# A change to a kernel

A Trainium2 kernel in raw Bass. Each change is traced through the code before it is run; then its result is given, and at the end why.

## The inputs

From the reference program:

~~~python
kernel_name = 'mk_seq_preln_d1_jaxref_r8_90a8a0'
~~~

The reference program's inputs, by name, type and shape:

~~~text
L0_attn_hidden_states: float32 [4, 512, 512]
L0_attn_Wq: float32 [4096, 512]
L0_attn_Wk: float32 [1024, 512]
L0_attn_Wv: float32 [1024, 512]
L0_attn_Wo: float32 [512, 4096]
L0_attn_Wg: float32 [4096, 512]
L0_attn_Win: float32 [32, 512]
L0_attn_dt_bias: float32 [32]
L0_attn_A_log_bias: float32 [32]
L0_attn_gnorm_w: float32 [128]
L0_ffn_W: float32 [512, 512]
L0_ffn_b: float32 [512]
L0_ffn_Wq: float32 [256, 512]
L0_ffn_Wk: float32 [256, 512]
L0_ffn_A: float32 [8, 16, 512]
L0_ffn_Bm: float32 [8, 512, 16]
~~~

## The kernel

This version passes the check below. Parts that the changes do not touch are left out, as marked.

~~~python
from contextlib import ExitStack
import numpy as np
import concourse.bass as bass
from concourse import mybir
ALU = mybir.AluOpType
ACT = mybir.ActivationFunctionType
AX = mybir.AxisListType
F32 = mybir.dt.float32
F32R = mybir.dt.float32r
P = 128
B, L, HID = 4, 512, 512
H, KVH, D = 32, 8, 128
C = 128
BL = 32
TB = C // BL
HG = H // KVH
NC = L // C
KT = HID // P
NT = B * NC
GW = HG * D
# ... lines 21 to 27 stand in the diff
LEAST_DT = 2.0 ** -60
def wait_ge(engine, sem, count):
# ... lines 30 to 40 stand in the diff
    for i, (lhs, rhs) in enumerate(pairs):
        if half and i == len(pairs) // 2:
            wait_ge(pe, *half)
        for j, (a, e) in enumerate(((0, 0), (1, 0), (0, 1))):
            mm = pe.matmul(out, lhs[a], rhs[e], start=(i == 0 and j == 0), stop=(i == len(pairs) - 1 and j == 2))
    return mm
def x_parts(keep, b, kt, t):
    return keep["shared"][:, b * KT + kt, 0, t], keep["shared"][:, b * KT + kt, 1, t]
def project(pe, keep, w, w0, b, into):
    return wide(pe, into[:, :, :].rearrange("p h t -> p (h t)"),
                [((w[0][:, kt, w0:w0 + D], w[1][:, kt, w0:w0 + D]), x_parts(keep, b, kt, slice(0, L))) for kt in range(KT)])
def rotate(dve, keep, bank, s):
    half, x = D // 2, bank[:, :, :].rearrange("p h t -> p (h t)")
    rope_a, rope_b, sin = keep["rope_a"], keep["rope_b"], keep["sin"]
    dve.tensor_tensor(rope_a[:, s, :], x, keep["cos"][:, :], ALU.mult)
    dve.tensor_tensor(rope_b[0:half, s, :], x[half:D, :], sin[0:half, :], ALU.mult)
    dve.tensor_tensor(rope_b[half:D, s, :], x[0:half, :], sin[half:D, :], ALU.mult).then_inc(keep["rope_terms"], 1)
def add_rope(pool, keep, n, b, r):
    s = (b + r) % 2
    pool.wait_ge(keep["rope_terms"], ROPED * n + r + 1)
# ... lines 61 to 68 stand in the diff
            return ctx.enter_context(nc.sbuf_tensor(name, shape, dt))
        def pb(name, shape):
            return ctx.enter_context(nc.psum_tensor(name, shape, F32))
        def sem(name):
            return ctx.enter_context(nc.semaphore(name))
        xin = sb("n_xin", [P, NT, HID])
# ... lines 75 to 79 left out
        xn = sb("n_xn", [P, NORM_SLOTS, HID])
        xt = sb("n_xt", [P, NORM_SLOTS, KT, P])
        win = sb("n_win", [P, KT, H])
# ... lines 83 to 99 stand in the diff
        pre_set, ex_set, u1_set, df_set, rc_set, ln_set, log_set = (sem(f"n_{n}_set") for n in (
            "pre", "ex", "u1", "df", "rc", "ln", "log"))
        gg_set, G_set, wexp_set, eg_set = sem("n_gg_set"), sem("n_G_set"), sem("n_wexp_set"), sem("n_eg_set")
        dt_set, dt_up_set, ln_dt_set, ln_dt_min = sem("n_dt_set"), sem("n_dt_up_set"), sem("n_ln_dt_set"), sem("n_ln_dt_min")
        row_set = [sem(f"n_row_set{k}") for k in range(TAB)]
        tabs_done, tabs_saved, g_out = sem("n_tabs_done"), sem("n_tabs_saved"), sem("n_g_out")
        block = ctx.enter_context(nc.Block())
# ... lines 107 to 140 stand in the diff
                pool.wait_ge(w_hi, j + 1)
                pool.tensor_tensor(dst(w[1], i), part(w_raw, i), dst(w[0], i).bitcast(F32), ALU.subtract).then_inc(w_lo, 1)
            pool.memset(ident[:, :], 0.0).then_inc(const_set, 1)
# ... lines 144 to 148 left out
            for b in range(B):
                c0, c1 = b * NC, (b + 1) * NC
                pool.wait_ge(mv_set, c1)
# ... lines 152 to 167 stand in the diff
            def statistics(b):
# ... lines 169 to 176 left out
            def normalise(i):
# ... lines 178 to 181 left out
                dve.tensor_scalar(xn[:, i % NORM_SLOTS, :], xin[:, i, :], mv[:, i, 0:1], rstd[:, i:i + 1],
                                  ALU.subtract, ALU.mult).then_inc(xn_set, 1)
            def low_part(i):
# ... lines 185 to 195 stand in the diff
                for i in range(b * NC, (b + 1) * NC):
                    if i % NC == 2 and b + 1 < B:
                        statistics(b + 1)
# ... lines 199 to 215 stand in the diff
            dve.wait_ge(df_set, 2)
            dve.wait_ge(log_set, 1)
            dve.tensor_tensor(ln[:, :], ln[:, :], df[:, :], ALU.subtract).then_inc(ln_set, 1)
# ... lines 219 to 225 left out
            for c in range(NC):
                at = slice(c * C, (c + 1) * C)
                scan = dve.tensor_tensor_scan(G[:, at], ones[:, :], gg[:, at], 0.0, ALU.mult, ALU.add)
            scan.then_inc(G_set, 1)
            dve.wait_ge(G_set, 1)
# ... lines 231 to 241 stand in the diff
                act.wait_ge(xt_done, i + 1)
                act.activation(x_part(0, i), pt[i % 2][:, :, :], ACT.Copy)
                if i >= NORM_SLOTS:
                    act.wait_ge(dt_done, i - NORM_SLOTS + 1)
                    act.wait_ge(lo_set, i - NORM_SLOTS + 1)
                act.activation(xt[:, i % NORM_SLOTS, :, :], pt[i % 2][:, :, :], ACT.Copy).then_inc(xt_saved, 1)
# ... lines 248 to 292 stand in the diff
                    pe.wait_ge(xt_saved, i - 1)
                for k in range(KT):
                    t = pe.transpose(pt[i % 2][:, k, :], xn[:, i % NORM_SLOTS, k * P:(k + 1) * P], ident[:, :])
# ... lines 296 to 301 stand in the diff
                                  start=(k == 0), stop=(k == KT - 1))
# ... lines 303 to 333 stand in the diff
        def sb(name, shape, dt=F32):
            return ctx.enter_context(nc.sbuf_tensor(name, shape, dt))
        def pb(name):
# ... lines 337 to 347 stand in the diff
        e_row = sb("e_row", [P, 2, HG, C])
        probs = sb("probs", [P, 2, HG, C])
        q_part = [sb(f"q_{e}", [P, HG, C], F32R) for e in ("hi", "lo")]
        k_part = [sb(f"k_{e}", [P, L], F32R) for e in ("hi", "lo")]
# ... lines 352 to 363 left out
        p_proj = [pb(f"p_proj{i}") for i in range(3)]
        p_y = [pb(f"p_y{i}") for i in range(2)]
        p_score, p_cst = (pb(n) for n in ("p_score", "p_cst"))
        p_tok = keep["p_tok"]
# ... lines 368 to 390 stand in the diff
        def unit(n, at):
            return UNITS * n + (at if ahead(n) else GATE_UNIT.index(at))
        def bank(n, b, at):
            return p_proj[BANKS[at] if ahead(n) else LAST_BANKS[GATE_UNIT.index(at)]]
# ... lines 395 to 403 left out
        def has_last(n):
            return not (isinstance(n, int) and n == 0)
        def more(n, c, by):
# ... lines 407 to 418 stand in the diff
                return table[c, b, bass.ds(g, 1)].rearrange("a h t -> a (h t)").to_broadcast([P, HG * C])
            def load_g(g, b, c):
                sp.dma_start(g_row[:, c % 2].rearrange("p h t -> p (h t)"), rows_of(g_dram, g, b, c)).then_inc(g_in[c % 2], 16)
            def load_e(g, b, c):
# ... lines 423 to 428 stand in the diff
                sp.dma_start(keep["gn"][:, :], io["gnorm_w"].rearrange("(p a) -> p a", a=1)).then_inc(keep["gn_in"], 16)
            def step(g, b, n):
                if not ahead(n):
                    for s in range(2):
                        sp.wait_ge(z_out[s], 16 * TB * (n - 2))
# ... lines 434 to 439 stand in the diff
                        sp.wait_ge(decay_set, m + 1)
# ... lines 441 to 455 left out
                    if not ahead(n):
                        for k in (SLOTS + 2 * c, SLOTS + 2 * c + 1):
# ... lines 458 to 465 stand in the diff
                            load_half("wq_t", g + 1, 2)
# ... lines 467 to 479 left out
        def _(pe):
# ... lines 481 to 488 stand in the diff
            def bank_free(n, b, at):
# ... lines 490 to 506 left out
            def next_unit(g, b, n, at):
                if not ahead(n):
                    return
# ... lines 510 to 532 stand in the diff
                if c == 0:
# ... lines 534 to 536 left out
                at = slice(c * C, (c + 1) * C)
                wide(pe, p_score[:, :, :], [([w[:, at] for w in k_part], [w[:, :, :] for w in q_part])]).then_inc(score_done, 1)
# ... lines 539 to 552 stand in the diff
                pe.wait_ge(probs_set, m + 1)
# ... lines 554 to 578 stand in the diff
                    chunk_state(n, c)
# ... lines 580 to 586 stand in the diff
                gates(g, b, n, 3)
# ... lines 588 to 605 stand in the diff
                    lo = dve.tensor_tensor(dst(wq[1], i), part(w_raw, i), dst(wq[0], i).bitcast(F32), ALU.subtract)
                lo.then_inc(q_split, 1)
# ... lines 608 to 673 left out
            def step(g, b, n):
# ... lines 675 to 683 left out
                rotate_next(g, b, n, K_UNIT, 0)
# ... lines 685 to 691 stand in the diff
                    q_low(n, b, c + 1)
                    make_z(n, c - 1)
                    opening_lows(n, (2 * c, 2 * c + 1))
                    rotate_next(g, b, n, Q_UNIT[c - 1], c)
# ... lines 696 to 703 stand in the diff
                make_z(n, 2)
# ... lines 705 to 716 left out
            make_z(LAST, 3)
# ... lines 718 to 726 stand in the diff
# ... lines 727 to 749 left out
            def squares(n, c):
                act.wait_ge(y_done, NC * n + c + 1)
                wait_ge(act, squares_set, NC * n + c)
                for h in range(HG):
# ... lines 754 to 777 stand in the diff
                    for k in pieces:
                        opening_high(act, keep, k)
            def step(g, b, n):
# ... lines 781 to 784 left out
# ... lines 785 to 791 stand in the diff
                for c in (1, 2):
# ... lines 793 to 800 stand in the diff
                if ahead(n):
# ... lines 802 to 804 left out
# ... lines 805 to 814 stand in the diff
                        act.wait_ge(unit_done, unit(n, Q_UNIT[3]) + 1)
# ... lines 816 to 821 left out
        def _(pool):
# ... lines 823 to 825 left out
            def row_landed(n, c):
                pool.wait_ge(g_in[c % 2], 16 * (2 * n + c // 2 + 1))
# ... lines 828 to 839 stand in the diff
# ... lines 840 to 844 left out
            def first():
# ... lines 846 to 849 left out
# ... lines 850 to 865 stand in the diff
# ... lines 866 to 887 left out
QA = E * DK + E * R // 2
# ... lines 889 to 954 left out
def heads(pe, keep, out, s, j, slot, opening=False, some=range(HP)):
# ... lines 956 to 965 left out
def output_stage(nc, io, keep):
    ident, raw_in, z_out, hi_set, lo_set, heads_done, z_hi, z_lo = (keep[k] for k in (
        "ident", "raw_in", "z_out", "hi_set", "lo_set", "heads_done", "z_hi", "z_lo"))
    tokens = keep["tokens"]
    SCALE = 1.0 / float(np.sqrt(np.float32(DK)))
    with ExitStack() as ctx:
        def sb(name, shape, dt=F32):
            return ctx.enter_context(nc.sbuf_tensor(name, shape, dt))
        def pb(name, shape=(P, HID)):
            return ctx.enter_context(nc.psum_tensor(name, list(shape), F32))
        def sem(name):
            return ctx.enter_context(nc.semaphore(name))
# ... lines 978 to 983 left out
        xt_part = [sb(f"xt_{n}", [P, KT, P], F32R) for n in ("hi", "lo")]
# ... lines 985 to 991 left out
        xn = sb("xn", [P, HID])
# ... lines 993 to 995 left out
        small_in = sem("small_in")
# ... lines 997 to 1000 left out
        xt_done, qk_done, keys_saved, prod_set, sc_set, mx_set, nmx_set, ew_set = (sem(s) for s in (
            "xt_done", "qk_done", "keys_saved", "prod_set", "sc_set", "mx_set", "nmx_set", "ew_set"))
# ... lines 1003 to 1024 left out
        def ahead(i):
            same = [(i + 1, j) for j in range(1, NP)] if has_before(i) and has_ahead(i, 1) else []
            return same + ([(i + 2, 0)] if has_ahead(i, 2) else [])
        @block.sync
        def _(sp):
            def load_x(b, u):
                sp.dma_start(tokens[:, u % 2, :], rows(io["x"], b, u)).then_inc(x_in[u % 2], 16)
# ... lines 1032 to 1250 left out
def build(nc, io):
    with ExitStack() as ctx:
        def sb(stack, name, shape, dt=F32):
# ... lines 1254 to 1259 stand in the diff
                "shared": sb(ctx, "shared", [P, H // 2, 2, HID], F32R),
                "gn": sb(ctx, "gn", [P, 1]),
                "p_tok": ctx.enter_context(nc.psum_tensor("p_tok", [P, HG, P], F32))}
        assert B * KT == H // 2 and L == HID
        keep["wq"] = [sb(ctx, f"wq_{part_}", [P, KT, GW], F32R) for part_ in ("hi", "lo")]
# ... lines 1265 to 1271 stand in the diff
        keep["z_hi"], keep["z_lo"] = (
            [w[:, :, :].rearrange("p k n -> p (k n)")[:, s * HP * P:(s + 1) * HP * P].rearrange("p (h t) -> p h t", h=HP)
             for s in range(2)] for w in keep["wq"])
        with ExitStack() as inner:
            keep["tab"] = sb(inner, "tab", [P, NC, TAB, B * H])
            keep["cos"] = sb(inner, "cos", [P, L])
            keep["sin"] = sb(inner, "sin", [P, L])
# ... lines 1279 to 1287 stand in the diff
        output_stage(nc, io, keep)
def rope_tables():
    inv = (1.0 / np.float32(10000.0) ** (np.arange(0, D, 2, dtype=np.float32) / np.float32(D))).astype(np.float32)
    ang = np.arange(L, dtype=np.float32)[:, None] * inv
    cos, sin = np.cos(ang).T, np.sin(ang).T
    return (np.ascontiguousarray(np.concatenate([cos, cos]), np.float32),
            np.ascontiguousarray(np.concatenate([-sin, sin]), np.float32))
def kernel(**inputs):
# ... lines 1296 to 1300 left out
    cos, sin = rope_tables()
    t = _np.ascontiguousarray
    by_group = lambda w, n: t(w.reshape(KVH, n, HID).transpose(0, 2, 1))
    arrays = {
# ... lines 1305 to 1307 left out
        "A_log_bias": t(a["L0_attn_A_log_bias"]),
# ... lines 1309 to 1315 stand in the diff
        "wqa_t": t(_np.concatenate([a["L0_ffn_Wq"].T, a["L0_ffn_A"][:E // 2].reshape(E * R // 2, HID).T,
# ... lines 1317 to 1322 left out
    io = {k: nc.dram_tensor(f"in_{k}", v.shape, _mybir.dt.from_np(v.dtype), kind="ExternalInput").ap()
          for k, v in arrays.items()}
# ... lines 1325 to 1328 left out
~~~

## The check

Each version is built for the chip and then run in the instruction-level simulator with its race detector on. The run must end, and the outputs must be finite and agree with the reference within bounds. A version can fail by a data race, a semaphore race, a deadlock, NaN or inf, wrong values, a read of memory that it has not written, or a refusal by the build. The simulator fills memory that was never written with NaN and refuses most reads of bytes that still belong to an earlier tile.

## Change 1, to the kernel above

~~~diff
--- before.py
+++ after.py
@@ -21,7 +21,7 @@
 EPS = 1e-5
 E, DK, R = 8, 32, 16
 NORM_SLOTS = 3
-UNITS = 10
+UNITS = 9
 ROPED = 1 + HG
 TAB = 2
 T_BIAS, T_W = range(TAB)
@@ -30,11 +30,12 @@
     if not isinstance(count, int) or count > 0:
         engine.wait_ge(sem, count)
 def part(w_raw, i):
-    return w_raw[i][:, :].rearrange("p (k n) -> p k n", k=KT if i == 0 else KT // 2)
+    return w_raw[0][:, 0:KT * D].rearrange("p (k n) -> p k n", k=KT) if i == 0 else (
+        w_raw[i][:, :].rearrange("p (k n) -> p k n", k=KT // 2))
 def dst(w, i):
     return w[:, :, :] if i == 0 else w[:, (i - 1) * 2:i * 2, :]
-def kv_piece(io, g):
-    return io["wkv_t"][bass.ds(g, 1)].rearrange("a (k p) n -> p (a k) n", p=P)
+def k_piece(io, g):
+    return io["wk_t"][bass.ds(g, 1)].rearrange("a (k p) n -> p (a k) n", p=P)
 def half_piece(w, g, i):
     return w[bass.ds(g, 1), (i - 1) * 2 * P:i * 2 * P].rearrange("a (k p) n -> p (a k) n", p=P)
 def wide(pe, out, pairs, half=None):
@@ -61,8 +62,9 @@
     out = keep["k"][:, b % 2, :] if r == 0 else keep["q"][b % 2][:, r - 1, :]
     pool.tensor_tensor(out, keep["rope_a"][:, s, :], keep["rope_b"][:, s, :], ALU.add).then_inc(keep["roped"], 1)
 def norm_stage(nc, io, keep):
-    shared, tab, ident, g_dram, e_dram, w_raw, wkv, wq, wg = (keep[k] for k in (
-        "shared", "tab", "ident", "g_dram", "e_dram", "w_raw", "wkv", "wq", "wg"))
+    shared, tab, ident, g_dram, e_dram, w_raw, wk, wq, wg = (keep[k] for k in (
+        "shared", "tab", "ident", "g_dram", "e_dram", "w_raw", "wk", "wq", "wg"))
+    v_dram, v_out, v_tok = keep["v_dram"], keep["v_out"], keep["v_tok"]
     assert B * H == P
     with ExitStack() as ctx:
         def sb(name, shape, dt=F32):
@@ -83,17 +85,22 @@
         hcol = sb("n_hcol", [P, 3])
         ones = sb("n_ones", [P, C])
         pre, ab, ex, u1, ln, df, rc, gg, G, wexp, dt, dt_up, ln_dt, eg = (xin[:, i, :] for i in range(14))
-        rows = sb("n_rows", [P, TAB, L])
+        rows = [ab, u1]
+        wv = [wg, [sb(f"n_wv_{part_}", [P, KT, GW], F32R) for part_ in ("hi", "lo")]]
+        v_rows = [xin[:, i, :] for i in (14, 15)] + [xn[:, i, :] for i in range(2)]
         pt = [pb(f"n_pt{i}", [P, KT, P]) for i in range(2)]
         pdt = pb("n_pdt", [P, L])
-        ptab = [pb(f"n_ptab{k}", [P, NC, P]) for k in range(TAB)]
+        ptab = pb("n_ptab", [P, NC, P])
         p_proj = [pb(f"n_p_proj{i}", [P, HG, P]) for i in range(2)]
+        pv = [keep["p_tok"][:, :, :].rearrange("p h t -> p (h t)"), pb("n_pv1", [P, L])]
         x_in = [sem(f"n_x_in{b}") for b in range(B)]
         x_first = sem("n_x_first")
-        small_in = sem("n_small_in")
-        kv_in, q_in, g_in, trig_in = sem("n_kv_in"), sem("n_q_in"), sem("n_g_in"), sem("n_trig_in")
-        unit_done, rope_terms, roped, v_set = sem("n_unit_done"), keep["rope_terms"], keep["roped"], keep["v_set"]
-        w_hi, w_lo = sem("n_w_hi"), sem("n_w_lo")
+        small_in, win_in = sem("n_small_in"), sem("n_win_in")
+        k_in, q_in, g_in, trig_in = sem("n_k_in"), sem("n_q_in"), sem("n_g_in"), sem("n_trig_in")
+        wv_in = [sem(f"n_wv_in{i}") for i in range(2)]
+        unit_done, rope_terms, roped = sem("n_unit_done"), keep["rope_terms"], keep["roped"]
+        v_done, v_set = sem("n_v_done"), sem("n_v_set")
+        w_hi, w_lo, wv_lo = sem("n_w_hi"), sem("n_w_lo"), sem("n_wv_lo")
         const_set, acol_set = sem("n_const_set"), sem("n_acol_set")
         stats_set, mv_set, var_set, rstd_set, xn_set = (sem(f"n_{n}_set") for n in ("stats", "mv", "var", "rstd", "xn"))
         xt_done, xt_saved, lo_set, dt_done = sem("n_xt_done"), sem("n_xt_saved"), sem("n_lo_set"), sem("n_dt_done")
@@ -107,34 +114,64 @@
         def x_part(e, i):
             b, c = i // NC, i % NC
             return shared[:, b * KT:(b + 1) * KT, e, c * P:(c + 1) * P]
+        TABLES = 4
+        V_LAG, TABLES_AT = 3, 9
+        def v_place(v):
+            if v >= 2 * NT - 2:
+                return (keep["k"][:, 1, :], v_tok[:, 1, :, :].rearrange("p c d -> p (c d)"))[v - (2 * NT - 2)]
+            return xin[:, v, :] if v < NT - 2 else v_rows[v % 4]
+        early_out, place_out = sem("n_early_out"), [sem(f"n_place_out{i}") for i in range(4)]
+        def v_count(v):
+            return early_out if v < NT - 2 else place_out[v % 4] if v < 2 * NT - 2 else v_out
         @block.sync
         def _(sp):
             def load_x(b):
                 sp.dma_start(xin[:, b * NC:(b + 1) * NC, :],
                              io["x"][b * L:(b + 1) * L, :].rearrange("(c p) n -> p c n", p=P)).then_inc(x_in[b], 16)
+            def store_v(v):
+                half, i = v // NT, v % NT
+                sp.wait_ge(v_set, v + 1)
+                sp.dma_start(v_dram[half * HG:(half + 1) * HG, i].rearrange("g s d -> s g d"),
+                             v_place(v).rearrange("p (g d) -> p g d", g=HG)).then_inc(v_count(v), 16)
             sp.dma_start(xin[:, 0:2, :], io["x"][0:2 * P, :].rearrange("(c p) n -> p c n", p=P)).then_inc(x_first, 16)
             sp.dma_start(xin[:, 2:NC, :], io["x"][2 * P:L, :].rearrange("(c p) n -> p c n", p=P)).then_inc(x_in[0], 16)
-            sp.dma_start(win[:, :, :], io["win_t"].rearrange("(k p) h -> p k h", p=P)).then_inc(small_in, 16)
+            for i in (1, 2):
+                sp.dma_start(part(w_raw, i), half_piece(io["wv_t"], 0, i)).then_inc(wv_in[0], 16)
+            sp.dma_start(win[:, :, :], io["win_t"].rearrange("(k p) h -> p k h", p=P)).then_inc(win_in, 16)
             load_x(1)
+            load_x(2)
+            load_x(3)
             for b in range(B):
                 at = slice(b * H, (b + 1) * H)
                 sp.dma_start(hcol[at, 0:1], io["dt_bias"].rearrange("(h a) -> h a", a=1)).then_inc(small_in, 16)
                 sp.dma_start(hcol[at, 1:2], io["A_log_bias"].rearrange("(h a) -> h a", a=1)).then_inc(small_in, 16)
-            load_x(2)
-            sp.dma_start(part(w_raw, 0), kv_piece(io, 0)).then_inc(kv_in, 16)
-            load_x(3)
+            sp.dma_start(part(w_raw, 0), k_piece(io, 0)).then_inc(k_in, 16)
+            sp.dma_start(keep["cos"][:, :], io["cos_t"]).then_inc(trig_in, 16)
+            sp.dma_start(keep["sin"][:, :], io["sin_t"]).then_inc(trig_in, 16)
+            sp.wait_ge(wv_lo, 2)
+            for i in (1, 2):
+                sp.dma_start(part(w_raw, i), half_piece(io["wv_t"], 1, i)).then_inc(wv_in[1], 16)
+            for v in range(8):
+                store_v(v)
+            sp.wait_ge(w_lo, 2)
             for i in (1, 2):
                 sp.dma_start(part(w_raw, i), half_piece(io["wq_t"], 0, i)).then_inc(q_in, 16)
-            sp.dma_start(keep["cos"][:, :], io["cos_t"]).then_inc(trig_in, 16)
-            sp.dma_start(keep["sin"][:, :], io["sin_t"]).then_inc(trig_in, 16)
-            sp.wait_ge(w_lo, 3)
+            for v in range(8, NT):
+                store_v(v)
+            sp.wait_ge(w_lo, 5)
             for i in (1, 2):
                 sp.dma_start(part(w_raw, i), half_piece(io["wg_t"], 0, i)).then_inc(g_in, 16)
+            for v in range(NT, NT + TABLES):
+                store_v(v)
             sp.wait_ge(G_set, 1)
             sp.dma_start(g_dram.rearrange("c b g h t -> (b g h) c t"), G[:, :].rearrange("h (c t) -> h c t", t=C)).then_inc(g_out, 16)
             sp.wait_ge(eg_set, 1)
             sp.dma_start(e_dram.rearrange("c b g h t -> (b g h) c t"), eg[:, :].rearrange("h (c t) -> h c t", t=C)).then_inc(g_out, 16)
+            for v in range(NT + TABLES, 2 * NT):
+                store_v(v)
             sp.wait_ge(g_out, 32)
+            for i in range(4):
+                sp.wait_ge(place_out[i], 16 * NT // 4)
         @block.gpsimd
         def _(pool):
             def w_low(j, w, i):
@@ -152,16 +189,15 @@
                 pool.tensor_scalar(var[:, c0:c1], mv[:, c0:c1, 1], EPS, None, ALU.add).then_inc(var_set, 1)
                 pool.wait_ge(var_set, b + 1)
                 pool.tensor_tensor(rstd[:, c0:c1], var[:, c0:c1], mhalf[:, c0:c1], ALU.pow).then_inc(rstd_set, 1)
-                if b == 1:
-                    w_low(0, wkv, 0)
-            w_low(1, wq, 1)
-            w_low(2, wq, 2)
+            w_low(2, wv[1], 1)
+            w_low(3, wv[1], 2)
+            w_low(4, wk, 0)
+            w_low(5, wq, 1)
+            w_low(6, wq, 2)
             add_rope(pool, keep, 0, 0, 0)
-            add_rope(pool, keep, 0, 0, 1)
-            w_low(3, wg, 1)
-            add_rope(pool, keep, 0, 0, 2)
-            w_low(4, wg, 2)
-            for r in range(3, ROPED):
+            w_low(7, wg, 1)
+            w_low(8, wg, 2)
+            for r in range(1, ROPED):
                 add_rope(pool, keep, 0, 0, r)
         @block.vector
         def _(dve):
@@ -185,11 +221,10 @@
                 dve.wait_ge(xt_saved, i + 1)
                 dve.tensor_tensor(x_part(1, i), xt[:, i % NORM_SLOTS], x_part(0, i).bitcast(F32), ALU.subtract).then_inc(lo_set, 1)
             def rotate_tile(r):
-                unit = r if r == 0 else r + 1
-                dve.wait_ge(unit_done, unit + 1)
+                dve.wait_ge(unit_done, r + 1)
                 if r >= 2:
                     dve.wait_ge(roped, r - 1)
-                rotate(dve, keep, p_proj[unit % 2], r % 2)
+                rotate(dve, keep, p_proj[r % 2], r % 2)
             dve.wait_ge(const_set, 3)
             statistics(0)
             for b in range(B):
@@ -199,17 +234,17 @@
                     normalise(i)
                     if i >= 2:
                         low_part(i - 2)
-                    if i == 11:
-                        dve.wait_ge(trig_in, 32)
-                        rotate_tile(0)
+                    if i == V_LAG:
+                        for h in (1, 2):
+                            dve.wait_ge(w_hi, h)
+                            dve.tensor_tensor(dst(wv[0][1], h), part(w_raw, h), dst(wv[0][0], h).bitcast(F32),
+                                              ALU.subtract).then_inc(wv_lo, 1)
             low_part(NT - 2)
             low_part(NT - 1)
             dve.wait_ge(ex_set, 1)
             dve.tensor_scalar(u1[:, :], ex[:, :], 1.0, None, ALU.add).then_inc(u1_set, 1)
             dve.wait_ge(u1_set, 1)
             dve.scalar_tensor_tensor(df[:, :], u1[:, :], -1.0, ex[:, :], ALU.add, ALU.subtract).then_inc(df_set, 1)
-            rotate_tile(1)
-            rotate_tile(2)
             dve.wait_ge(df_set, 1)
             dve.wait_ge(rc_set, 1)
             dve.tensor_tensor(df[:, :], df[:, :], rc[:, :], ALU.mult).then_inc(df_set, 1)
@@ -231,11 +266,12 @@
             dve.wait_ge(ln_dt_set, 1)
             dve.tensor_tensor(ln_dt[:, :], ln_dt[:, :], pre[:, :], ALU.min).then_inc(ln_dt_min, 1)
             dve.wait_ge(ln_dt_min, 1)
-            dve.tensor_tensor(rows[:, T_BIAS, :], ln_dt[:, :], G[:, :], ALU.subtract).then_inc(row_set[T_BIAS], 1)
-            rotate_tile(3)
+            dve.tensor_tensor(rows[T_BIAS][:, :], ln_dt[:, :], G[:, :], ALU.subtract).then_inc(row_set[T_BIAS], 1)
             dve.wait_ge(wexp_set, 1)
-            dve.tensor_tensor(rows[:, T_W, :], dt[:, :], wexp[:, :], ALU.mult).then_inc(row_set[T_W], 1)
-            rotate_tile(4)
+            dve.tensor_tensor(rows[T_W][:, :], dt[:, :], wexp[:, :], ALU.mult).then_inc(row_set[T_W], 1)
+            dve.wait_ge(trig_in, 32)
+            for r in range(ROPED):
+                rotate_tile(r)
         @block.scalar
         def _(act):
             def halves(i):
@@ -248,45 +284,65 @@
             def w_high(w, i, loaded, count):
                 act.wait_ge(loaded, count)
                 act.activation(dst(w[0], i), part(w_raw, i), ACT.Copy).then_inc(w_hi, 1)
-            act.wait_ge(small_in, 16 * (1 + 2 * B))
-            act.activation(hcol[:, 2:3], hcol[:, 1:2], ACT.Exp).then_inc(acol_set, 1)
+            def save_v(v):
+                act.wait_ge(v_done, v + 1)
+                if NT + 2 <= v < 2 * NT - 2:
+                    act.wait_ge(place_out[v % 4], 16 * ((v - (NT - 2)) // 4))
+                if v in (NT - 2, NT - 1, NT, NT + 1):
+                    act.wait_ge(xt_done, NT)
+                act.activation(v_place(v), pv[v % 2][:, :], ACT.Copy).then_inc(v_set, 1)
             for i in range(NT):
                 halves(i)
-                if i == 5:
-                    w_high(wkv, 0, kv_in, 16)
-                if i == 8:
-                    w_high(wq, 1, q_in, 32)
+                if i == 0:
+                    w_high(wv[0], 1, wv_in[0], 32)
+                    w_high(wv[0], 2, wv_in[0], 32)
                 if i == 9:
-                    w_high(wq, 2, q_in, 32)
-                if i == 13:
-                    act.wait_ge(unit_done, 2)
-                    act.activation(keep["v_t"][:, :], p_proj[1][:, :, :].rearrange("p h t -> p (h t)"), ACT.Copy).then_inc(v_set, 1)
+                    w_high(wv[1], 1, wv_in[1], 32)
+                    w_high(wv[1], 2, wv_in[1], 32)
+                if i == 11:
+                    w_high(wk, 0, k_in, 16)
+                    act.wait_ge(small_in, 16 * 2 * B)
+                    act.activation(hcol[:, 2:3], hcol[:, 1:2], ACT.Exp).then_inc(acol_set, 1)
+                if i >= V_LAG:
+                    save_v(i - V_LAG)
+            for v in range(NT - V_LAG, NT):
+                save_v(v)
             act.wait_ge(dt_done, NT)
+            act.wait_ge(early_out, 16 * (NT - 2))
             act.activation(ab[:, :], pdt[:, :], ACT.Abs, bias=hcol[:, 0:1]).then_inc(pre_set, 1)
             act.wait_ge(pre_set, 1)
             act.activation(ex[:, :], ab[:, :], ACT.Exp, scale=-1.0).then_inc(ex_set, 1)
             act.activation(pre[:, :], pdt[:, :], ACT.Identity, bias=hcol[:, 0:1]).then_inc(pre_set, 1)
-            w_high(wg, 1, g_in, 32)
+            save_v(NT)
             act.wait_ge(u1_set, 1)
             act.activation(ln[:, :], u1[:, :], ACT.Ln).then_inc(log_set, 1)
             act.wait_ge(log_set, 1)
             act.activation(rc[:, :], ln[:, :], ACT.Exp, scale=-1.0).then_inc(rc_set, 1)
-            w_high(wg, 2, g_in, 32)
+            save_v(NT + 1)
             act.wait_ge(dt_up_set, 1)
             act.activation(ln_dt[:, :], dt_up[:, :], ACT.Ln).then_inc(ln_dt_set, 1)
+            save_v(NT + 2)
+            w_high(wq, 1, q_in, 32)
+            w_high(wq, 2, q_in, 32)
+            save_v(NT + 3)
             act.wait_ge(G_set, 1)
             for c in range(NC):
                 at = slice(c * C, (c + 1) * C)
                 w = act.activation(wexp[:, at], G[:, at], ACT.Exp, scale=-1.0, bias=G[:, (c + 1) * C - 1:(c + 1) * C])
             w.then_inc(wexp_set, 1)
             act.activation(eg[:, :], G[:, :], ACT.Exp).then_inc(eg_set, 1)
+            for v in range(NT + 4, NT + TABLES_AT):
+                save_v(v)
+            w_high(wg, 1, g_in, 32)
+            w_high(wg, 2, g_in, 32)
             for j, k in enumerate((T_BIAS, T_W)):
                 act.wait_ge(tabs_done, j + 1)
-                act.activation(tab[:, :, k, :], ptab[k][:, :, :], ACT.Copy).then_inc(tabs_saved, 1)
+                act.activation(tab[:, :, k, :], ptab[:, :, :], ACT.Copy).then_inc(tabs_saved, 1)
+            for v in range(NT + TABLES_AT, 2 * NT):
+                save_v(v)
         @block.tensor
         def _(pe):
             pe.wait_ge(const_set, 4)
-            pe.wait_ge(small_in, 16 * (1 + 2 * B))
             def turn(i):
                 pe.wait_ge(xn_set, i + 1)
                 if i >= 2:
@@ -296,6 +352,8 @@
                 t.then_inc(xt_done, 1)
             def dt_rows(i):
                 b, c = i // NC, i % NC
+                if i == 0:
+                    pe.wait_ge(win_in, 16)
                 pe.wait_ge(xt_saved, i + 1)
                 for k in range(KT):
                     m = pe.matmul(pdt[b * H:(b + 1) * H, c * P:(c + 1) * P], win[:, k, :], xt[:, i % NORM_SLOTS, k, :],
@@ -303,31 +361,48 @@
                 m.then_inc(dt_done, 1)
             def turn_table(k):
                 pe.wait_ge(row_set[k], 1)
+                if k:
+                    pe.wait_ge(tabs_saved, 1)
                 for c in range(NC):
-                    t = pe.transpose(ptab[k][:, c, :], rows[:, k, c * C:(c + 1) * C], ident[:, :])
+                    t = pe.transpose(ptab[:, c, :], rows[k][:, c * C:(c + 1) * C], ident[:, :])
                 t.then_inc(tabs_done, 1)
-            def project_q(h):
-                if h == 1:
-                    pe.wait_ge(v_set, 1)
-                else:
-                    pe.wait_ge(rope_terms, max(h, 1))
-                project(pe, keep, wq, h * D, 0, p_proj[h % 2]).then_inc(unit_done, 1)
+            def values(v):
+                half, i = v // NT, v % NT
+                if i == 0:
+                    if half:
+                        pe.wait_ge(w_lo, 2)
+                    else:
+                        pe.wait_ge(wv_lo, 2)
+                pe.wait_ge(lo_set, i + 1)
+                if v >= 2:
+                    pe.wait_ge(v_set, v - 1)
+                wide(pe, pv[v % 2][:, :], [(x_parts(keep, i // NC, kt, slice(i % NC * P, (i % NC + 1) * P)),
+                                            (wv[half][0][:, kt, :], wv[half][1][:, kt, :])) for kt in range(KT)]).then_inc(v_done, 1)
+            def project_tile(r):
+                if r == 0:
+                    pe.wait_ge(w_lo, 3)
+                    pe.wait_ge(lo_set, NC)
+                if r == 1:
+                    pe.wait_ge(w_lo, 5)
+                if r >= 2:
+                    pe.wait_ge(rope_terms, r - 1)
+                project(pe, keep, *((wq, (r - 1) * D) if r else (wk, 0)), 0, p_proj[r % 2]).then_inc(unit_done, 1)
             for i in range(NT):
                 turn(i)
                 if i:
                     dt_rows(i - 1)
-                if i == 9:
-                    pe.wait_ge(w_lo, 1)
-                    pe.wait_ge(lo_set, NC)
-                    project(pe, keep, wkv, 0, 0, p_proj[0]).then_inc(unit_done, 1)
-                if i == 12:
-                    project(pe, keep, wkv, D, 0, p_proj[1]).then_inc(unit_done, 1)
+                if i >= V_LAG:
+                    values(i - V_LAG)
             dt_rows(NT - 1)
-            pe.wait_ge(w_lo, 3)
-            for h in range(HG):
-                project_q(h)
+            for v in range(NT - V_LAG, NT + TABLES_AT):
+                values(v)
             for k in (T_BIAS, T_W):
                 turn_table(k)
+            for r in range(ROPED):
+                project_tile(r)
+                values(NT + TABLES_AT + r)
+            for v in range(NT + TABLES_AT + ROPED, 2 * NT):
+                values(v)
 def attention_stage(nc, io, keep):
     shared, tab, ident, g_dram, e_dram, z_dram = (keep[k] for k in ("shared", "tab", "ident", "g_dram", "e_dram", "z_dram"))
     with ExitStack() as ctx:
@@ -337,11 +412,10 @@
             return ctx.enter_context(nc.psum_tensor(name, [P, HG, P], F32))
         def sem(name):
             return ctx.enter_context(nc.semaphore(name))
-        w_raw, wkv, wq, wg = (keep[k] for k in ("w_raw", "wkv", "wq", "wg"))
-        k, q, v_t = keep["k"], keep["q"], keep["v_t"]
+        w_raw, wk, wq, wg = (keep[k] for k in ("w_raw", "wk", "wq", "wg"))
+        k, q, v_tok, v_dram = keep["k"], keep["q"], keep["v_tok"], keep["v_dram"]
         q.append(sb("q1", [P, HG, L]))
         k_tok = sb("k_tok", [P, NC, D])
-        v_tok = sb("v_tok", [P, NC, D])
         stab = sb("stab", [P, 2, NC, TAB, HG])
         xw = sb("xw", [P, 2, HG, D])
         g_row = sb("g_row", [P, 2, HG, C])
@@ -368,23 +442,24 @@
         w_in = [sem(f"w_in{i}") for i in range(3)]
         g_in = [sem(f"g_in{i}") for i in range(2)]
         e_in = [sem(f"e_in{i}") for i in range(2)]
+        v_in = [sem(f"v_in{i}") for i in range(2)]
         z_out = keep["z_out"]
-        rope_terms, roped, v_set = keep["rope_terms"], keep["roped"], keep["v_set"]
+        rope_terms, roped = keep["rope_terms"], keep["roped"]
         unit_done, score_done, y_done = sem("unit_done"), sem("score_done"), sem("y_done")
         cst_done, tok_done = sem("cst_done"), sem("tok_done")
         probs_set, state_set, qs_set, z_set = sem("probs_set"), sem("state_set"), sem("qs_set"), sem("z_set")
         turned = sem("turned")
         gate_set, tanh_set, decay_set = sem("gate_set"), sem("tanh_set"), sem("decay_set")
-        k_split, v_split, q_split, g_split = sem("k_split"), sem("v_split"), sem("q_split"), sem("g_split")
-        wk_hi, wv_hi, wq_hi, wg_hi = sem("wk_hi"), sem("wv_hi"), sem("wq_hi"), sem("wg_hi")
+        k_split, q_split, g_split = sem("k_split"), sem("q_split"), sem("g_split")
+        wk_hi, wq_hi, wg_hi = sem("wk_hi"), sem("wq_hi"), sem("wg_hi")
         squares_set, tok_saved = sem("squares_set"), sem("tok_saved")
         masked_set, xw_set = sem("masked_set"), sem("xw_set")
         q_hi_set, q_lo_set, k_hi_set, k_lo_set = sem("q_hi_set"), sem("q_lo_set"), sem("k_hi_set"), sem("k_lo_set")
         svar_set, srstd_set, stab_set, const_set = sem("svar_set"), sem("srstd_set"), sem("stab_set"), sem("const_set")
         block = ctx.enter_context(nc.Block())
-        K_UNIT, V_UNIT, Q_UNIT, GATE_UNIT = 0, 9, (2, 4, 6, 7), (1, 3, 5, 8)
+        K_UNIT, Q_UNIT, GATE_UNIT = 0, (2, 4, 6, 7), (1, 3, 5, 8)
         LAST = B * KVH - 1
-        BANKS = (0, 1, 2, 1, 0, 2, 1, 0, 2, 1)
+        BANKS = (0, 1, 2, 0, 1, 2, 0, 1, 2)
         LAST_BANKS = (0, 1, 2, 0)
         def ahead(n):
             return not (isinstance(n, int) and n == LAST)
@@ -407,12 +482,17 @@
             return not (isinstance(n, int) and NC * n + c + by >= NC * B * KVH)
         def group_ahead(g):
             return not (isinstance(g, int) and g == KVH - 1)
+        def v_loads(g, b):
+            return 16 * (B // 2 * g + b // 2 + 1)
         def e_slot(b, c):
             return (3 * b + c - 1) % 2
         @block.sync
         def _(sp):
-            def load_kv(g):
-                sp.dma_start(part(w_raw, 0), kv_piece(io, g)).then_inc(w_in[0], 16)
+            def load_k(g):
+                sp.dma_start(part(w_raw, 0), k_piece(io, g)).then_inc(w_in[0], 16)
+            def load_v(g, b):
+                sp.dma_start(v_tok[:, b % 2], v_dram[bass.ds(g, 1), b * NC:(b + 1) * NC].rearrange(
+                    "a c s d -> s (a c) d")).then_inc(v_in[b % 2], 16)
             def load_half(w, g, i):
                 sp.dma_start(part(w_raw, i), half_piece(io[w], g, i)).then_inc(w_in[i], 16)
             def rows_of(table, g, b, c):
@@ -423,6 +503,7 @@
                 s = e_slot(b, c)
                 sp.dma_start(e_row[:, s].rearrange("p h t -> p (h t)"), rows_of(e_dram, g, b, c)).then_inc(e_in[s], 16)
             def first():
+                load_v(0, 0)
                 load_g(0, 0, 0)
                 load_g(0, 0, 1)
                 load_e(0, 0, 1)
@@ -434,6 +515,12 @@
                     sp.wait_ge(y_done, NC * n)
                     for k in range(SLOTS):
                         load_opening(sp, io, keep, k)
+                if ahead(n):
+                    if has_last(n):
+                        sp.wait_ge(y_done, NC * n)
+                    else:
+                        sp.wait_ge(keep["v_out"], 16 * 2)
+                    load_v(g + (b + 1) // B, (b + 1) % B)
                 for c in range(NC):
                     m = NC * n + c
                     if more(n, c, 2):
@@ -458,8 +545,8 @@
                             load_opening(sp, io, keep, k)
                     if group_ahead(g):
                         if b == 0 and c == 1:
-                            wait_ge(sp, v_split, g)
-                            load_kv(g + 1)
+                            wait_ge(sp, k_split, g)
+                            load_k(g + 1)
                         if b == 0 and c == 2:
                             wait_ge(sp, g_split, 2 * g)
                             load_half("wq_t", g + 1, 1)
@@ -481,8 +568,6 @@
             def taken(n, at):
                 if at in GATE_UNIT:
                     wait_ge(pe, gate_set, NC * n + GATE_UNIT.index(at) + 1)
-                elif at == V_UNIT:
-                    pe.wait_ge(v_set, n + 2)
                 else:
                     r = 0 if at == K_UNIT else 1 + Q_UNIT.index(at)
                     pe.wait_ge(rope_terms, ROPED * (n + 1) + r + 1)
@@ -510,23 +595,15 @@
                 bank_free(n, b, at)
                 if b == B - 1 and at == K_UNIT:
                     pe.wait_ge(k_split, g + 1)
-                if b == B - 1 and at == V_UNIT:
-                    pe.wait_ge(v_split, g + 1)
                 if b == B - 1 and at == Q_UNIT[0]:
                     pe.wait_ge(q_split, g + 1)
-                w, w0 = (wkv, 0) if at == K_UNIT else (wkv, D) if at == V_UNIT else (wq, Q_UNIT.index(at) * D)
+                w, w0 = (wk, 0) if at == K_UNIT else (wq, Q_UNIT.index(at) * D)
                 project(pe, keep, w, w0, (b + 1) % B, bank(n, b, at)).then_inc(unit_done, 1)
             def k_turn(n, b):
                 pe.wait_ge(roped, ROPED * n + 1)
-                wait_ge(pe, tok_saved, 2 * n)
+                wait_ge(pe, tok_saved, n)
                 for c in range(NC - 1):
                     t = pe.transpose(p_tok[:, c, :], k[:, b % 2, c * C:(c + 1) * C], ident[:, :])
-                t.then_inc(tok_done, 1)
-            def v_turn(n):
-                pe.wait_ge(v_set, n + 1)
-                pe.wait_ge(tok_saved, 2 * n + 1)
-                for c in range(NC):
-                    t = pe.transpose(p_tok[:, c, :], v_t[:, c * C:(c + 1) * C], ident[:, :])
                 t.then_inc(tok_done, 1)
             def scores(n, c):
                 m = NC * n + c
@@ -539,14 +616,14 @@
             def chunk_state(n, c):
                 pe.wait_ge(xw_set, 3 * n + c + 1)
                 if c == 0:
-                    pe.wait_ge(tok_saved, 2 * n + 1)
+                    pe.wait_ge(tok_saved, n + 1)
                 wait_ge(pe, state_set, 3 * n + c)
                 pe.matmul(p_cst[:, :, :], k_tok[:, c, :], xw[:, c % 2, :, :], start=True, stop=True).then_inc(cst_done, 1)
-            def mix(n, c):
+            def mix(g, b, n, c):
                 m = NC * n + c
                 wait_ge(pe, z_set, m - 1)
                 if c == 0:
-                    pe.wait_ge(tok_saved, 2 * n + 2)
+                    pe.wait_ge(v_in[b % 2], v_loads(g, b))
                 else:
                     pe.wait_ge(qs_set, 3 * n + c)
                     pe.wait_ge(state_set, 3 * n + c)
@@ -554,25 +631,24 @@
                 for h in range(HG):
                     if c:
                         pe.matmul(p_y[c % 2][:, h, :], qs[:, h, :], state[:, c % 2, h, :], start=True, stop=False)
-                    mm = pe.matmul(p_y[c % 2][:, h, :], probs[:, c % 2, h, :], v_tok[:, c, :], start=(c == 0), stop=True)
+                    mm = pe.matmul(p_y[c % 2][:, h, :], probs[:, c % 2, h, :], v_tok[:, b % 2, c, :], start=(c == 0), stop=True)
                 mm.then_inc(y_done, 1)
             def first():
                 k_turn(0, 0)
-                v_turn(0)
             def straight(first, step):
                 first()
                 for n in range(LAST + 1):
                     step(n // B, n % B, n)
             def first_heads(n, some):
                 if not ahead(n):
-                    pe.wait_ge(tok_saved, 2 * n + 2)
+                    pe.wait_ge(tok_saved, n + 1)
                     heads(pe, keep, p_tok[:, :, :].rearrange("p h t -> p (h t)"), 0, 0, 0, opening=True, some=some)
             def step(g, b, n):
                 scores(n, 0)
                 next_unit(g, b, n, K_UNIT)
                 chunk_state(n, 0)
                 gates(g, b, n, 0)
-                mix(n, 0)
+                mix(g, b, n, 0)
                 for c in (1, 2):
                     scores(n, c)
                     next_unit(g, b, n, Q_UNIT[c - 1])
@@ -580,7 +656,7 @@
                     gates(g, b, n, c)
                     if c == 2:
                         first_heads(n, range(0, 2))
-                    mix(n, c)
+                    mix(g, b, n, c)
                 next_unit(g, b, n, Q_UNIT[2])
                 scores(n, 3)
                 next_unit(g, b, n, Q_UNIT[3])
@@ -588,18 +664,14 @@
                 first_heads(n, range(2, 4))
                 if ahead(n):
                     k_turn(n + 1, b + 1)
-                next_unit(g, b, n, V_UNIT)
-                mix(n, 3)
-                if ahead(n):
-                    v_turn(n + 1)
+                mix(g, b, n, 3)
                 first_heads(n, range(4, HP))
             straight(first, step)
         @block.vector
         def _(dve):
-            def kv_low(hi_sem, done, g, w0):
-                dve.wait_ge(hi_sem, g)
-                dve.tensor_tensor(wkv[1][:, :, w0:w0 + D], part(w_raw, 0)[:, :, w0:w0 + D],
-                                  wkv[0][:, :, w0:w0 + D].bitcast(F32), ALU.subtract).then_inc(done, 1)
+            def k_low_weights(g):
+                dve.wait_ge(wk_hi, g)
+                dve.tensor_tensor(wk[1][:, :, :], part(w_raw, 0), wk[0][:, :, :].bitcast(F32), ALU.subtract).then_inc(k_split, 1)
             def q_low_weights(g):
                 for i in (1, 2):
                     dve.wait_ge(wq_hi, 2 * g + (i - 2))
@@ -685,7 +757,7 @@
                 make_state(n, b, 0)
                 make_gate(g, b, n, 0)
                 if group_ahead(g) and b == B - 2:
-                    kv_low(wk_hi, k_split, g + 1, 0)
+                    k_low_weights(g + 1)
                 for c in (1, 2):
                     make_probs(n, c)
                     scale_q(g, b, n, c)
@@ -696,8 +768,6 @@
                     turn_z(n, c - 1)
                     make_state(n, b, c)
                     make_gate(g, b, n, c)
-                    if c == 1 and group_ahead(g) and b == B - 1:
-                        kv_low(wv_hi, v_split, g + 1, D)
                 rotate_next(g, b, n, Q_UNIT[2], 3)
                 make_probs(n, 3)
                 scale_q(g, b, n, 3)
@@ -718,9 +788,9 @@
             turn_z(LAST, 3)
         @block.scalar
         def _(act):
-            def kv_high(done, g, w0):
+            def k_high_weights(g):
                 act.wait_ge(w_in[0], 16 * g)
-                act.activation(wkv[0][:, :, w0:w0 + D], part(w_raw, 0)[:, :, w0:w0 + D], ACT.Copy).then_inc(done, 1)
+                act.activation(wk[0][:, :, :], part(w_raw, 0), ACT.Copy).then_inc(wk_hi, 1)
             def half_high(w, i, done, loads):
                 act.wait_ge(w_in[i], 16 * loads)
                 act.activation(dst(w[0], i), part(w_raw, i), ACT.Copy).then_inc(done, 1)
@@ -754,24 +824,14 @@
                     s = act.activation(square[:, h, :], p_y[c % 2][:, h, :], ACT.Square, scale=2.0 / float(np.sqrt(D)),
                                        accum_out=ssum[:, c, h:h + 1])
                 s.then_inc(squares_set, 1)
-            def save_v_rows(n, b):
-                act.wait_ge(unit_done, unit(n, V_UNIT) + 1)
-                act.wait_ge(tok_done, 2 * n + 2)
-                act.activation(v_t[:, :], bank(n, b, V_UNIT)[:, :, :].rearrange("p h t -> p (h t)"), ACT.Copy).then_inc(v_set, 1)
             def save_k(n):
-                act.wait_ge(tok_done, 2 * n + 1)
+                act.wait_ge(tok_done, n + 1)
                 wait_ge(act, cst_done, 3 * n)
                 act.activation(k_tok[:, 0:NC - 1, :], p_tok[:, 0:NC - 1, :], ACT.Copy).then_inc(tok_saved, 1)
-            def save_v(n):
-                act.wait_ge(tok_done, 2 * n + 2)
-                wait_ge(act, xw_set, 3 * n)
-                wait_ge(act, y_done, NC * n)
-                act.activation(v_tok[:, :, :], p_tok[:, :, :], ACT.Copy).then_inc(tok_saved, 1)
             def first():
                 k_high(0, 0)
                 save_k(0)
                 q_high(0, 0, 0)
-                save_v(0)
                 make_decay(0, 0, 0)
             def opening_highs(n, pieces):
                 if not ahead(n):
@@ -785,7 +845,7 @@
                 make_tanh(g, b, n, 0)
                 if group_ahead(g) and b == B - 2:
                     act.wait_ge(unit_done, unit(n, K_UNIT) + 1)
-                    kv_high(wk_hi, g + 1, 0)
+                    k_high_weights(g + 1)
                 if not ahead(n):
                     act.wait_ge(keep["gn_in"], 16)
                 opening_highs(n, (0, 1))
@@ -793,8 +853,6 @@
                     squares(n, c - 1)
                     q_high(n, b, c + 1)
                     make_decay(n, b, c + 1)
-                    if c == 1 and group_ahead(g) and b == B - 1:
-                        kv_high(wv_hi, g + 1, D)
                     make_tanh(g, b, n, c)
                     opening_highs(n, (2 * c, 2 * c + 1))
                 squares(n, 2)
@@ -805,10 +863,8 @@
                 if ahead(n):
                     save_k(n + 1)
                     q_high(n + 1, b + 1, 0)
-                    save_v_rows(n, b)
                     if group_ahead(g) and b == B - 1:
                         half_high(wg, 1, wg_hi, 2 * g + 2)
-                    save_v(n + 1)
                     if group_ahead(g) and b == B - 1:
                         half_high(wg, 2, wg_hi, 2 * g + 2)
                     if group_ahead(g) and b == B - 2:
@@ -828,12 +884,12 @@
             def mask(n, c):
                 pool.affine_select(out=g_row[:, c % 2], in_=g_row[:, c % 2], compare_op=ALU.is_ge, fill=masked,
                                    base=0, pattern=[[0, HG], [1, C]], channel_multiplier=-1).then_inc(masked_set, 1)
-            def make_xw(n, b, c):
+            def make_xw(g, n, b, c):
                 if c == 0:
-                    pool.wait_ge(tok_saved, 2 * n + 2)
+                    pool.wait_ge(v_in[b % 2], v_loads(g, b))
                     pool.wait_ge(stab_set, n + 1)
                 wait_ge(pool, cst_done, 3 * n + (c - 1 if c else 0))
-                v = v_tok[:, c, :].unsqueeze(1).to_broadcast([P, HG, D])
+                v = v_tok[:, b % 2, c, :].unsqueeze(1).to_broadcast([P, HG, D])
                 w = stab[:, b % 2, c, T_W, :].unsqueeze(2).to_broadcast([P, HG, D])
                 pool.tensor_tensor(xw[:, c % 2], v, w, ALU.mult).then_inc(xw_set, 1)
             def rms(n, c):
@@ -850,16 +906,18 @@
                 row_landed(0, 1)
                 mask(0, 1)
             def step(g, b, n):
-                make_xw(n, b, 0)
+                make_xw(g, n, b, 0)
                 if has_last(n):
                     rms(n - 1, 3)
-                make_xw(n, b, 1)
+                make_xw(g, n, b, 1)
                 row_landed(n, 2)
                 if ahead(n):
+                    if not has_last(n):
+                        pool.wait_ge(keep["v_out"], 16 * 2)
                     add_rope(pool, keep, n + 1, b + 1, 0)
                 mask(n, 2)
                 rms(n, 0)
-                make_xw(n, b, 2)
+                make_xw(g, n, b, 2)
                 row_landed(n, 3)
                 if ahead(n):
                     add_rope(pool, keep, n + 1, b + 1, 1)
@@ -1254,6 +1312,7 @@
             return stack.enter_context(nc.sbuf_tensor(name, shape, dt))
         keep = {"g_dram": nc.dram_tensor("g_scratch", [NC, B, KVH, HG, C], F32).ap(),
                 "e_dram": nc.dram_tensor("e_scratch", [NC, B, KVH, HG, C], F32).ap(),
+                "v_dram": nc.dram_tensor("v_scratch", [KVH, NT, P, D], F32).ap(),
                 "z_dram": nc.dram_tensor("z_scratch", [NT, 2, P, H, C // 2], F32).ap(),
                 "ident": sb(ctx, "ident", [P, P]),
                 "w_raw": [sb(ctx, f"w_raw{i}", [P, 2 * GW]) for i in range(3)],
@@ -1265,7 +1324,7 @@
         keep["q0"] = sb(ctx, "q0", [P, HG, L])
         keep["z_out"] = [ctx.enter_context(nc.semaphore(f"z_out{i}")) for i in range(2)]
         keep["raw_in"] = [ctx.enter_context(nc.semaphore(f"raw_in{i}")) for i in range(SLOTS)]
-        for name in ("gn_in", "hi_set", "lo_set", "heads_done", "rope_terms", "roped", "v_set"):
+        for name in ("gn_in", "hi_set", "lo_set", "heads_done", "rope_terms", "roped", "v_out"):
             keep[name] = ctx.enter_context(nc.semaphore(name))
         keep["raw"] = [r[:, :] for r in keep["w_raw"]] + [keep["q0"][:, 0:2, :].rearrange("p h t -> p (h t)")]
         keep["tokens"] = keep["q0"][:, 2:4, :]
@@ -1279,9 +1338,9 @@
             keep["rope_a"] = sb(inner, "rope_a", [P, 2, L])
             keep["rope_b"] = sb(inner, "rope_b", [P, 2, L])
             keep["k"] = sb(inner, "k", [P, 2, L])
-            keep["v_t"] = sb(inner, "v_t", [P, L])
+            keep["v_tok"] = sb(inner, "v_tok", [P, 2, NC, D])
             keep["q"] = [keep["q0"]]
-            for name, width in (("wkv", 2 * D), ("wg", GW)):
+            for name, width in (("wk", D), ("wg", GW)):
                 keep[name] = [sb(inner, f"{name}_{part_}", [P, KT, width], F32R) for part_ in ("hi", "lo")]
             norm_stage(nc, io, keep)
             attention_stage(nc, io, keep)
@@ -1309,7 +1368,8 @@
         "gnorm_w": t(a["L0_attn_gnorm_w"]),
         "wq_t": by_group(a["L0_attn_Wq"], GW),
         "wg_t": by_group(a["L0_attn_Wg"], GW),
-        "wkv_t": t(_np.concatenate([by_group(a["L0_attn_Wk"], D), by_group(a["L0_attn_Wv"], D)], axis=2)),
+        "wk_t": by_group(a["L0_attn_Wk"], D),
+        "wv_t": t(a["L0_attn_Wv"].reshape(2, GW, HID).transpose(0, 2, 1)),
         "wo_t": t(a["L0_attn_Wo"].T),
         "w_t": t(a["L0_ffn_W"].T),
         "b": t(a["L0_ffn_b"]),
~~~

### Trace

1. The hunks, in order.
 - UNITS 10→9. `part` for i == 0 now uses columns 0:512 of `w_raw[0]`. `k_piece` replaces `kv_piece`.
 - norm stage: `rows = [ab, u1]`, `wv = [wg, new pair]`, `v_rows` in xin 14, 15 and xn 0, 1, one `ptab` bank, `pv` = p_tok and a new bank, and new semaphores.
 - norm sync: loads reordered, V stores added, `w_lo` waits renumbered.
 - norm pool: `w_low` numbered 2..8, ropes moved.
 - norm vector, scalar, tensor: V projection added, the K/Q rotation moved to the end.
 - attention: V unit, `v_turn`, `save_v` removed; `load_v` from DRAM into a two-slot `v_tok`; `tok_saved` and `tok_done` count one per n.
 - build: `v_scratch`, `wk`, `v_tok`, `v_out`; host arrays.

2. PSUM in the norm stage: pt 2, pdt 1, ptab 1, p_proj 2, pv1 1, p_tok 1, which is 8 banks. The old count was 2+1+2+2+1 = 8. It fits.

3. SBUF in the norm stage. Added: `n_wv` pair, KT*GW*4 = 8 KiB each, 16 KiB. Removed: `n_rows` 4 KiB, wkv→wk saves 2*(4*128*4) = 4 KiB, and `v_t` 2 KiB becomes `v_tok` 4 KiB. Net about +10 KiB. Attention drops its own 2 KiB `v_tok` and the 4 KiB of wkv and gains 2 KiB. The norm total: shared 128, w_raw 12, wq 16, q0 8, ident 0.5, tab 2*4*128*4 = 4, cos/sin 4, rope 8, k 4, v_tok 4, wk 4, wg 16, which is 208.5 KiB. Does this already exceed 208? `shared` is [P, H//2, 2, HID] = 16*2*512*4 = 64 KiB, so the sum is 144.5. Norm: xin 32, xn 6, xt 6, win 4*32*4 = 0.5, ones 0.5, wv 16, small, 61. Total near 206 KiB.

4. That is near the limit, so in bytes. Keep: 65536 + w_raw 12288 + wq 16384 + q0 8192 + ident 512 + gn 4 + tab 4096 + cos/sin 4096 + rope 8192 + k 4096 + v_tok 4096 + wk 4096 + wg 16384 = 147972. Norm: 32768 + 6144 + 6144 + 512 + 512 + 12 + 16384 = 62476, with left-out small tensors (stats, mv, var, rstd, mhalf) of perhaps 2 KiB. The sum is 210448 plus those; the limit is about 212,800. About 2.3 KiB remains. Statistics for 16 tiles at 6 floats are 384 B, mv 128 B, three vectors at 64 B. It fits on the printed lines.

5. Aliases: `w_raw[1]` is [P, 1024]: half pieces are 2*512, correct. `v_rows` and `v_place`: v 0..13 use xin[v]; v = 14..29 use v_rows[v%4]; 30, 31 use k slot 1 and v_tok slot 1. v=14→v_rows[2]=xn 0, 15→xn 1, 16→xin 14, 17→xin 15. xn 0,1 are read by transposes, xin 14, 15 by normalise; `if v in (14,15,16,17): act.wait_ge(xt_done, NT)` covers both, since xt_done 16 implies xn_set 16. For v ≤ 13, is xin[v] already read? values(v) waits `lo_set >= v+1`, which follows normalise(v). Statistics for that tile precede normalise. Closed.

6. Counts on `place_out`: index v%4, v=14..29, four each. v=18 (index 2, second use) waits 16*((18-14)//4)=16; v=29 waits 16*3=48, its fourth use. `NT + 2 <= v` starts at 18. Final wait is 16*16//4 = 64, Python giving (16*16)//4 = 64. Per slot only one store is in flight, so the counts are exact. early_out waits 16*14=224, the full total. Closed.

7. `pre, ab, ...` are xin 0..13. `ab` writes wait early_out 224, and `pre`, `ex` follow. DVE's u1 comes after ex_set. `rows` = ab (T_BIAS) and u1 (T_W): ab last read by the Exp into ex; the DVE write into it follows ln_dt, downstream of ex_set. u1 read by Ln (log_set 1) and df; the write comes after wexp_set. log_set is waited by DVE. Does the DVE's own u1 read in df complete first? DVE waits df_set 1. Closed.

8. Weight semaphore order. w_hi increments by ACT: wv0 1, 2 (1,2), wv1 1, 2 (3,4), wk (5), wq (6,7), wg (8,9). Pool `w_low(j)` waits `w_hi >= j+1`: j=2→3 wv1/1, 3→4, 4→5 wk, 5→6 and 6→7 wq, 7→8, 8→9 wg. DVE waits 1, 2 for wv0. w_lo: wv1 2, wk 3, wq 5, wg 7. Sync `w_lo 2` before the wq load over w_raw, `w_lo 5` before wg: right. PE waits wv_lo 2, w_lo 2, w_lo 3, w_lo 5: right. Does the ACT copy wv[0][0] = wg get overwritten while V half 0 is read? `w_high(wg)` follows save_v(NT+8=24), so v_done 25 > 16. Pool's wg low waits w_hi 8. Closed.

9. Could sync deadlock? Sync waits wv_lo 2 (DVE at i=3), loads wv half 1, then stores v 0..7: save_v(7) occurs at ACT i=10, after `i == 9` waits wv_in[1] 32, which is issued earlier. Then `w_lo 2`: pool's w_low(2) sits after the b loop, which needs mv_set 16, from statistics(3), issued by DVE at i=10. ACT and PE go on meanwhile. Stores 8..15: save_v(12) at i=15, 13..15 after the loop. v=14 waits xt_done 16, fine. Next `w_lo 5` needs w_hi 7, the wq high after save_v(NT+2=18). save_v(18) waits place_out[2] 16, the store of 14, issued before that wait. Store of 16 comes after it, and save_v(19) waits place_out[3], store of 15: also earlier. ACT then: G_set, eg, save_v(20): waits place_out[0] 16, store of 16, which sync issues after w_lo 5. Pool w_low(6) needs only w_hi 7, satisfied. Sync stores 16..19, then G_set, eg_set: eg precedes save_v(20). Stores 20..31 then follow.

10. save_v(20..24) needs PE. PE runs values up to 24, then turn_table(T_BIAS), row_set. Values(24) needs v_set 23. ACT saves to 24, then wg highs: g_in 32 was issued before stores 16. tabs_done 1 and tabs_saved, tabs_done 2, then save_v(25...). PE: turn_table(1) waits tabs_saved 1. DVE row_set needs log_set etc.: ACT Ln of ln_dt comes before; wexp is set. PE then project_tile(0), values(25), ... values(29) with r=0..4; project_tile(2) waits rope_terms 1, DVE after trig_in 32 (issued early). rotate_tile(2) waits roped 1: pool add_rope r=0 precedes w_low(7), which needs w_hi 8, served. r=1.. after w_low(8). rotate_tile(3) waits roped 2. No cycle.

11. Does add_rope write q0 or k slot 0 while others use them? v=30 uses k slot 1, which norm ropes (b=0) do not touch. p_tok as pv[0]: v=30 (even) is read by ACT, v=31 pv1. Attention then reuses the p_tok bank and p_proj banks. `v_out` stores of v=30, 31 are not waited by sync at the stage end.

12. What holds k slot 1 and v_tok slot 1 in attention? Pool's `add_rope(pool, keep, n+1, b+1, 0)` for n=0 waits `v_out >= 32`; sync's load_v(0,1) waits the same. But v_dram read order: load_v(0,0) reads groups 0, rows 0..3, written by v=0..3, whose early_out was waited by ACT only. Is sync ordered behind? Sync waited g_out 32, whose G/eg stores follow ACT's early_out wait through ab, and the Block ends with a stage barrier on the left-out side. Half 0 v 14, 15, 16.. are covered by place_out; v 30, 31 by v_out before load_v at n=0. Does load_v(0,0) touch 30's bytes? v=30 covers groups 4..7, tile 14: no. Closed.

13. v_in counts: `v_loads(g,b)` = 16*(2g + b//2 + 1); slot b%2 loads twice per group. (0,0)→16, (0,2)→32, (1,0)→48. Right. Slot reuse: load_v for n+1 waits `y_done >= NC*n`, i.e. head n−1 finished its mixes; its other reader make_xw(n−1) on pool is covered since y of n−1 chunk 3 needs state_set from cst_done from xw. Only one load per slot is in flight. For `has_last(n)` with a runtime n it takes y_done; n=0 is a literal int under `steps`. In the last step sync is not ahead, so no load. `(b + 1) // B` carries the group.

14. Does sync stall? load_v in step n waits y_done NC*n before the load_g of step n's later chunks: rows c=0, 1 for n came earlier. The finish of step n−1 needs g rows up to c=3 of n−1, loaded in step n−1's iterations. `more(n, c, 2)` loads two ahead, so row (n−1, c=3) is issued at step n−1, c=1. E rows are loaded one or more chunks ahead likewise. z stores of head n−1 may be issued in step n afterwards; mix (n−1,3) does not need them on the printed lines, and z_out guards later slots. No cycle shows.

15. UNITS renumbering: K 0, gates 1,3,5,8, Q 2,4,6,7 is nine. BANKS 0,1,2,0,1,2,0,1,2, so nine units over three banks stay cyclic across heads. Unit u reuses the bank of u−3. The next head's unit 0 (bank 0) follows unit 6 (Q3), unit 1 follows 7, unit 2 follows 8. `bank_free` lies on left-out lines; it is unprinted and unchanged, so it must derive from BANKS or from a fixed offset of three. In the old table units 0..9 had banks 0,1,2,1,0,2,1,0,2,1, irregular, so a search over BANKS is implied. The first head: p_proj banks in attention are fresh.

16. tok_saved: k_turn(n) waits n, chunk_state n+1, first_heads n+1; save_k waits tok_done n+1. p_tok is used by k_turn and, in the last step, by first_heads, both behind tok_saved, so consistent. k_tok overwritten after cst_done 3n. `mix` c=0 previously waited on V saved; now v_in. Old PE transposes of v are gone. The k_split wait for load_k: b==0, c==1, group g waits k_split g, so the previous split is done; ACT k_high waits w_in[0] 16*g. Its wk high write waits unit_done of unit(n,K_UNIT)+1 at b=B−2: this head's K_UNIT projects b+1 = B−1 of group g, the last use of the old wk; DVE low follows wk_hi. Right.

17. Opening loads on `w_raw[0]` at the last head: load waits remain `y_done` at NC*n; the last group's reads of w_raw[0] ended at k_split. Gated.

18. Host: wv_t reshape(2, 512, 512).transpose(0,2,1) gives [half, HID, GW], consumed by half_piece as 2*P rows per i. V row tile = x^T as lhs, wv as rhs, out [tokens, 4 heads*128]. store "g s d -> s g d" matches. Engines: ACT reads PSUM, DMA touches only SBUF and DRAM. `v_out` semaphore with 2 increments in flight is only waited at the sum.

19. Remaining doubt: pv[0] against PE in pairs: values(v) waits v_set v−1, so bank v%2 was read. ptab: turn 1 waits tabs_saved 1. xt_done wait and dt_done fine. small_in is 16*2*B = 128, all increments. Riskiest new access is v=30, 31 stores crossing into attention; `pool.wait_ge(keep["v_out"], 16 * 2)` and the sync twin close it. The forecast is a pass, with space and left-out `bank_free` as residual risk.

Verdict before the run: it passes the check (chance of passing: 75 in 100).

### Result

The version passed the check. It also gave the right result on a Trainium2 chip.

## Why change 1 passed

A near version failed with a semaphore race:

~~~text
SemaphoreRace: Activation (I-500) waits for semaphore $112 v_out >= 224, which can be met by SP (I-75) (incremented it to 16), SP (I-77) (incremented it to 32), SP (I-79) (incremented it to 48), SP (I-81) (incremented it to 64), SP (I-83) (incremented it to 80), SP (I-85) (incremented it to 96), SP (I-87) (incremented it to 112), SP (I-89) (incremented it to 128), SP (I-94) (incremented it to 144), SP (I-96) (incremented it to 160), SP (I-98) (incremented it to 176), SP (I-100) (incremented it to 192), SP (I-102) (incremented it to 208), SP (I-104) (incremented it to 224) and also by SP (I-77) (incremented it to 32), SP (I-79) (incremented it to 48), SP (I-81) (incremented it to 64), SP (I-8 [cut]
~~~

From that version to this one:

~~~diff
--- before.py
+++ after.py
@@ -121,6 +121,7 @@
                 return (keep["k"][:, 1, :], v_tok[:, 1, :, :].rearrange("p c d -> p (c d)"))[v - (2 * NT - 2)]
             return xin[:, v, :] if v < NT - 2 else v_rows[v % 4]
-        def v_place_free(v):
-            return 0 if v < NT + 2 or v >= 2 * NT - 2 else v - 3
+        early_out, place_out = sem("n_early_out"), [sem(f"n_place_out{i}") for i in range(4)]
+        def v_count(v):
+            return early_out if v < NT - 2 else place_out[v % 4] if v < 2 * NT - 2 else v_out
         @block.sync
         def _(sp):
@@ -132,5 +133,5 @@
                 sp.wait_ge(v_set, v + 1)
                 sp.dma_start(v_dram[half * HG:(half + 1) * HG, i].rearrange("g s d -> s g d"),
-                             v_place(v).rearrange("p (g d) -> p g d", g=HG)).then_inc(v_out, 16)
+                             v_place(v).rearrange("p (g d) -> p g d", g=HG)).then_inc(v_count(v), 16)
             sp.dma_start(xin[:, 0:2, :], io["x"][0:2 * P, :].rearrange("(c p) n -> p c n", p=P)).then_inc(x_first, 16)
             sp.dma_start(xin[:, 2:NC, :], io["x"][2 * P:L, :].rearrange("(c p) n -> p c n", p=P)).then_inc(x_in[0], 16)
@@ -170,5 +171,6 @@
                 store_v(v)
             sp.wait_ge(g_out, 32)
-            sp.wait_ge(v_out, 16 * (2 * NT - 2))
+            for i in range(4):
+                sp.wait_ge(place_out[i], 16 * NT // 4)
         @block.gpsimd
         def _(pool):
@@ -285,6 +287,6 @@
             def save_v(v):
                 act.wait_ge(v_done, v + 1)
-                if v_place_free(v):
-                    act.wait_ge(v_out, 16 * v_place_free(v))
+                if NT + 2 <= v < 2 * NT - 2:
+                    act.wait_ge(place_out[v % 4], 16 * ((v - (NT - 2)) // 4))
                 if v in (NT - 2, NT - 1, NT, NT + 1):
                     act.wait_ge(xt_done, NT)
@@ -307,5 +309,5 @@
                 save_v(v)
             act.wait_ge(dt_done, NT)
-            act.wait_ge(v_out, 16 * (NT - 2))
+            act.wait_ge(early_out, 16 * (NT - 2))
             act.activation(ab[:, :], pdt[:, :], ACT.Abs, bias=hcol[:, 0:1]).then_inc(pre_set, 1)
             act.wait_ge(pre_set, 1)
@@ -518,5 +520,5 @@
                         sp.wait_ge(y_done, NC * n)
                     else:
-                        sp.wait_ge(keep["v_out"], 16 * 2 * NT)
+                        sp.wait_ge(keep["v_out"], 16 * 2)
                     load_v(g + (b + 1) // B, (b + 1) % B)
                 for c in range(NC):
@@ -912,5 +914,5 @@
                 if ahead(n):
                     if not has_last(n):
-                        pool.wait_ge(keep["v_out"], 16 * 2 * NT)
+                        pool.wait_ge(keep["v_out"], 16 * 2)
                     add_rope(pool, keep, n + 1, b + 1, 0)
                 mask(n, 2)
~~~

The easiest place to break is the reuse of V staging buffers while their stores to `v_dram` are still in flight. `early_out` takes only v = 0..13, and ACT waits for 16·14 = 224, its whole total, before `ab` and the other temporaries overwrite xin. Each rotating buffer has its own `place_out[v % 4]`. `save_v` waits on it before refilling, so that semaphore never has two stores in flight. `v_out` keeps only stores 30 and 31 and is waited on at 32, again the total.

The near version put all 32 stores on `v_out` and waited for the prefix `16 * (NT - 2)`. `save_v` calls for 14 and 15 precede that wait, so their stores could already be counting. The message shows this: 224 can be met by fourteen increments from I-75 to I-104, and also by a set that starts at I-77. The rest is cut, but the later member is likely store 14. One early tile could then be overwritten while still being read. The checker's message and the Trainium skill's DMA page agree here: two DMAs in flight on one semaphore can fill each other's count, and the page's remedy is one semaphore per in-flight slot.

The trace in hindsight. The forecast was right. Step 6 decided it: four stores per `place_out`, waits of 16 and 48, a final 64, and `early_out` at its full 224 all recount correctly. Step 18 closes `v_out` "only waited at the sum", which is 32.

Step 12 is false where it says "half 0 v 14, 15, 16..": half 0 ends at v = 15, and 16 is half 1, since 16 // 16 = 1. `place_out` covers all three anyway.

Step 4's 2 KiB of small tensors, step 12's stage barrier, step 14's row loads and step 15's `bank_free` rested on left-out lines or a guess. The result settles the doubts about space and `bank_free`. Step 19 named stores 30 and 31 as riskiest, while the near version failed at the wait for 224.

To carry over. When a change stores reused buffers by DMA, list every increment that can be in flight at each wait on the store semaphore. A wait for a prefix holds only if each later increment of that semaphore is ordered after the wait or after the increments that the wait counts, so check for that order, one semaphore per slot or a wait at the full total.
